# A change to a kernel

A Trainium2 kernel in raw Bass. Each change is traced through the code before it is run; then its result is given, and at the end why.

## The inputs

From the reference program:

~~~python
kernel_name = 'mk_adaln_d1_jaxref_r4_dd7f69'
_drawn_inputs = setup_inputs
def setup_inputs(seed: int=0):
    np.random.seed(seed)
    _w = jnp.asarray
    def _L0_attn_setup():
        import jax, jax.numpy as jnp
        import numpy as np
        BH = 32
        BW = 32
        key = jax.random.key(seed)
        k1, k2, k3, k4 = jax.random.split(key, 4)
        B, S, K, N = (2, 512, 1024, 1024)
        data = jax.random.normal(k1, (B, S, K), dtype=jnp.float32)
        weight = jax.random.normal(k2, (N, K), dtype=jnp.float32) * 0.02
        bias = jax.random.normal(k3, (N,), dtype=jnp.float32) * 0.02
        Nb, Kb = (N // BH, K // BW)
        block_on = jax.random.uniform(k4, (Nb, Kb)) < 0.3
        mask = jnp.repeat(jnp.repeat(block_on, BH, axis=0), BW, axis=1).astype(jnp.int32)
        return {'data': data, 'mask': mask, 'weight': weight, 'bias': bias}
    _L0_attn_in = _L0_attn_setup()
    def _L0_ffn_setup():
        import jax, jax.numpy as jnp
        import numpy as np
        D_MODEL = 1024
        D_FF = 2752
        def _dequant_matmul(x, w_int, s):
            w = w_int.astype(jnp.float32) * s
            return x @ w.T
        key = jax.random.key(seed)
        ks = jax.random.split(key, 7)
        x = jax.random.normal(ks[0], (4, 512, D_MODEL), dtype=jnp.float32)
        gate_w = jax.random.randint(ks[1], (D_FF, D_MODEL), -128, 128, dtype=jnp.int32)
        up_w = jax.random.randint(ks[2], (D_FF, D_MODEL), -128, 128, dtype=jnp.int32)
        down_w = jax.random.randint(ks[3], (D_MODEL, D_FF), -128, 128, dtype=jnp.int32)
        gate_s = jax.random.uniform(ks[4], (D_FF, 1), dtype=jnp.float32) * 0.01
        up_s = jax.random.uniform(ks[5], (D_FF, 1), dtype=jnp.float32) * 0.01
        down_s = jax.random.uniform(ks[6], (D_MODEL, 1), dtype=jnp.float32) * 0.01
        return {'x': x, 'gate_w': gate_w, 'gate_s': gate_s, 'up_w': up_w, 'up_s': up_s, 'down_w': down_w, 'down_s': down_s}
    _L0_ffn_in = _L0_ffn_setup()
    _L0_c = _w((lambda *s: np.random.randn(*s).astype(np.float32) * 0.05)(1, 1024))
    _L0_wmod = _w((lambda *s: np.random.randn(*s).astype(np.float32) * 0.05)(1024, 6 * 1024) * 1024 ** (-0.5))
    _d = {'L0_attn_data': _L0_attn_in['data'], 'L0_attn_mask': _L0_attn_in['mask'], 'L0_attn_weight': _L0_attn_in['weight'], 'L0_attn_bias': _L0_attn_in['bias'], 'L0_ffn_gate_w': _L0_ffn_in['gate_w'], 'L0_ffn_gate_s': _L0_ffn_in['gate_s'], 'L0_ffn_up_w': _L0_ffn_in['up_w'], 'L0_ffn_up_s': _L0_ffn_in['up_s'], 'L0_ffn_down_w': _L0_ffn_in['down_w'], 'L0_ffn_down_s': _L0_ffn_in['down_s'], 'L0_c': _L0_c, 'L0_wmod': _L0_wmod}
    _x0 = _d['L0_attn_data']
    _d['L0_attn_data'] = jax.random.normal(jax.random.fold_in(jax.random.key(seed), 1), (1, 2048, 1024), dtype=_x0.dtype)
    del _x0
    return _d
def setup_inputs(seed=0):
    import zlib
    import numpy as np
    out = dict(_drawn_inputs(seed))
    spreads = {}
    factors = {'L0_attn_bias': 7.937}
    for name, (base, spread) in spreads.items():
        noise = np.random.default_rng([zlib.crc32(name.encode()), seed]).standard_normal(out[name].shape)
        drawn = base * np.exp(spread * noise) if base else spread * noise
        out[name] = jnp.asarray(drawn.astype(out[name].dtype))
    for name, factor in factors.items():
        out[name] = (out[name] * factor).astype(out[name].dtype)
    return out
~~~

## The kernel

This version passes the check below. Parts that the changes do not touch are left out, as marked.

~~~python
from contextlib import ExitStack
import concourse.bass as bass
from concourse import mybir
F32 = mybir.dt.float32
F16 = mybir.dt.float16
I32 = mybir.dt.int32
ALU = mybir.AluOpType
ACT = mybir.ActivationFunctionType
AXX = mybir.AxisListType.X
P = 128
EPS = 1e-5
GATE_FLOOR = 0.25
def adaln_kernel(nc, data, mask, weight, bias, gate_w, gate_s, up_w, up_s, down_w, down_s, c_in, wmod, out):
    T, D = data.shape[1], data.shape[2]
    F = gate_w.shape[0]
    Q = 32
    A = P // Q
    KT = D // P
    KA = D // A
    NT = T // P
    H = 512
    FT = F // P
    FL = F - FT * P
    FA = FT * Q
    NF = FT + 1
    assert FL == P // 2 and NF % 2 == 0 and D == 2 * H and KA == KT * Q
    BT = H // P
    NB = T // H
    NQ = 4
    QB = D // Q // NQ
    FC = 3
    CF = FT // FC
    LO = 2048.0
    W_MAX = 128.0
    x_v = data.rearrange("o (n p) d -> (o n) p d", p=P)
    out_v = out.rearrange("o (n p) d -> (o n) p d", p=P)
    x1_d = nc.dram_tensor("x1_scratch", (NT, P, D), F32).ap()
    h_d = nc.dram_tensor("h_scratch", (NT, P, 2 * D), F16).ap()
    h_blk = h_d.rearrange("(b t) p e -> b p t e", t=BT)
    w_v = weight.rearrange("(q b j) (a k) -> q a j b k", q=NQ, j=Q, a=A)
    m_v = mask.rearrange("(q b j) (a k) -> q a j b k", q=NQ, j=Q, a=A)
# ... lines 42 to 46 left out
    with ExitStack() as ctx:
        ctx.enter_context(nc.allow_non_contiguous_dma(reason="the scales of the weights, once, 22 KB"))
        def sem(name):
            return ctx.enter_context(nc.semaphore(name))
        wgu = ctx.enter_context(nc.sbuf_tensor("wgu", [P, FT * 2 * D + D], F16))
        wgu_u = wgu[:, :].rearrange("p (u e) -> p u e", e=D)
        gbs = ctx.enter_context(nc.sbuf_tensor("gbs", [P, D], F32))
        small = ctx.enter_context(nc.sbuf_tensor("small", [P, 304], F32))
        WORK = nc.sbuf_bytes_remaining // 64 * 64
        work = ctx.enter_context(nc.sbuf_tensor("work", [P, WORK // 4], F32))
        top = [0, 0]
        def carve(phase, nbytes, dt=F32):
            o = top[phase]
            top[phase] = o + nbytes
            assert top[phase] <= WORK, (phase, top[phase], WORK)
            v = work[:, o // 4:(o + nbytes) // 4]
            return v if dt == F32 else v.bitcast(dt)
# ... lines 64 to 74 left out
        NS = 3
# ... lines 76 to 85 left out
        DC = A * CF * Q
# ... lines 87 to 89 left out
        wst = [pre[:, 2048 * k:2048 * (k + 1)] for k in range(2)]
        mst = [pre[:, 4096 + 2048 * k:4096 + 2048 * (k + 1)].bitcast(I32) for k in range(2)]
        NM = 3
        PIECE = KT * H
        mp = [pre[:, 8192 + PIECE * k:8192 + PIECE * (k + 1)] for k in range(NM)]
# ... lines 95 to 102 left out
        def cols(n):
            used[0] += n
            assert used[0] <= 304
            return small[:, used[0] - n:used[0]]
        cvec = cols(KT)
        csil = cols(KT)
        colm = cols(4 * KT)
        sgs = cols(NF)
        sus = cols(NF)
        msum = [cols(QB * KT) for _ in range(2)]
        bnst = [cols(12) for _ in range(2)]
        mv = [cols(2) for _ in range(2)]
        ve = [cols(1) for _ in range(2)]
        rstd = [cols(1) for _ in range(2)]
        mhalf = cols(1)
        eps = cols(1)
        one = cols(1)
        two = cols(1)
        bmx = cols(4)
        bma = cols(4)
        sc = cols(10)
        spare = cols(5)
        pA = ctx.enter_context(nc.psum_tensor("pA", [P, 4, H], F32))
        pB = ctx.enter_context(nc.psum_tensor("pB", [P, 4, H], F32))
        z1T, z2T = pB[:, 0:2, :], pB[:, 2:4, :]
        colp = pB[:, 2, 0:2 * KT]
        colp2 = pA[:, 3, 0:2 * KT]
        sump = pB[:, 3, 0:QB * KT]
        rowp = [pB[:, 2:4, :].rearrange("p h n -> p (h n)"),
                pB[:, 0:2, :].rearrange("p h n -> p (h n)")]
        consts_set = sem("consts_set")
        c_loaded = sem("c_loaded")
        silu_c_done = sem("silu_c_done")
        scales_loaded = sem("scales_loaded")
        bias_loaded = sem("bias_loaded")
        ds_loaded = sem("ds_loaded")
        piece_loaded = [sem(f"piece_loaded{k}") for k in range(NM)]
        dve_summed = sem("dve_summed")
        pool_summed = sem("pool_summed")
        piece_scaled = sem("piece_scaled")
        acc_used = sem("acc_used")
        cols2_copied = sem("cols2_copied")
        wm_loaded = [sem(f"wm_loaded{k}") for k in range(2)]
        mask_summed = sem("mask_summed")
        mask_total = sem("mask_total")
        mask_bits = sem("mask_bits")
        w_masked = sem("w_masked")
        w_turned = sem("w_turned")
        cols1_ready = sem("cols1_ready")
        cols2_ready = sem("cols2_ready")
        ga_ready = sem("ga_ready")
        gb_ready = sem("gb_ready")
        bounds_in = sem("bounds_in")
        bounds_out = sem("bounds_out")
        dve_step = sem("dve_step")
# ... lines 158 to 168 left out
        pair_free = sem("pair_free")
# ... lines 170 to 182 left out
        gu_done = sem("gu_done")
        silu_done = sem("silu_done")
        h2_done = sem("h2_done")
        h2hi_done = sem("h2hi_done")
        down_done = sem("down_done")
        down_read = sem("down_read")
        tmp_ready = sem("tmp_ready")
        scaled = sem("scaled")
        res_ready = sem("res_ready")
        x1_loaded = [sem(f"x1_loaded{k}") for k in range(4)]
        res_stored = [sem(f"res_stored{k}") for k in range(4)]
        PIECE_COUNT = [16 * (m // NM + 1) for m in range(12)]
        DVE_SUMMED = {0: 2, 1: 4, 2: 6, 3: 8, 4: 9, 5: 10, 6: 12, 8: 14, 10: 15}
        POOL_SUMMED = {7: 2, 9: 4, 11: 5}
        UNIT_INC = 16 * A
        ND = FC * (D // P) + 1
        primed = (h2_done, res_ready, dn_turned, dn_cast, down_read)
        PRIMED = 1
        NCONST = 12
        block = ctx.enter_context(nc.Block())
        class Tile:
            def __init__(self, j, o):
                self.j, self.o = j, o
                self.n, self.half, self.par = 2 * j + o, j + o // 2, o % 2
            def __add__(self, d):
                return Tile(self.j, self.o + d)
        LAST = NT - 1
        FIRST_LOOPED, PAIRS = 5, (NT - 8) // 2
        def static(t, lo, hi):
            return not isinstance(t.n, int) or lo <= t.n <= hi
        def each_tile(eng, step, first=0):
            for i in range(first, FIRST_LOOPED):
                step(Tile(0, i))
            with eng.Fori(0, PAIRS) as j:
                step(Tile(j, FIRST_LOOPED))
                step(Tile(j, FIRST_LOOPED + 1))
            for i in range(FIRST_LOOPED + 2 * PAIRS, NT + 1):
                step(Tile(0, i))
        def units(t):
            if static(t, 2, LAST):
                for s in range(NS):
                    r = NS * (t.o - 2) + s
                    yield s, 2 * NS * t.j + r, NS * t.j + r // 2, r % 2
            if not static(t, 0, LAST - 1) and static(t, 0, LAST):
                yield 0, NS * (NT - 2), FT, 0
        NU = 2 * FT + 1
        assert NS * (NT - 2) == 2 * FT
        def trailing(t):
            return {0: [], 1: [], 2: [], 3: [Tile(0, 0), Tile(0, 1)]}.get(t.n if isinstance(t.n, int) else None, [t + (-2)])
        def halves_of(v, h, src):
            if v in (2, 5):
                return [(acc[v][:, h * H:(h + 1) * H], src)]
            by_tile = acc[v].rearrange("p (c a i) -> p a c i", c=KT, a=A)
            return [(by_tile[:, 2 * h + k], src[:, k * KA:(k + 1) * KA].rearrange("p (c i) -> p c i", c=KT))
                    for k in range(A // 2)]
        def wait_summed(eng, m):
            if m in DVE_SUMMED:
                eng.wait_ge(dve_summed, DVE_SUMMED[m])
            else:
                eng.wait_ge(pool_summed, POOL_SUMMED[m])
        @block.sync
        def _(sp):
            def load_x(t):
                sp.dma_start(xt[t.par], x_v[t.n]).then_inc(x_loaded[t.par], 16)
            def load_piece(m):
                if m >= NM:
                    wait_summed(sp, m - NM)
                dst = mp[m % NM].rearrange("p (t n) -> p t n", t=KT)
                sp.dma_start(dst, mod_v[:, :, m * H:(m + 1) * H]).then_inc(piece_loaded[m % NM], 16)
            def load_units(t):
                for s, u, c, g in units(t):
                    if static(t, 3, NT):
                        sp.wait_ge(unit_turned, u - NS + 1)
                    dst = stg[s].rearrange("p (b k) -> p b k", b=A)
                    for a in range(A):
                        rows = slice(Q * a, Q * (a + 1))
                        if isinstance(c, int) and c == FT:
                            for gg in range(2):
                                sp.dma_start(dst[rows, 2 * gg:2 * gg + 2], gu_l[gg][a]).then_inc(unit_loaded[s], 16)
                        else:
                            sp.dma_start(dst[rows], gu_v[g][c, a]).then_inc(unit_loaded[s], 16)
            def load_quarter(q):
                if q >= 2:
                    sp.wait_ge(w_turned, q - 1)
                for a in range(A):
                    rows = slice(Q * a, Q * (a + 1))
                    sp.dma_start(mst[q % 2].rearrange("p (b k) -> p b k", b=QB)[rows], m_v[q, a])\
                      .then_inc(wm_loaded[q % 2], 16)
                    sp.dma_start(wst[q % 2].rearrange("p (b k) -> p b k", b=QB)[rows], w_v[q, a])\
                      .then_inc(wm_loaded[q % 2], 16)
            load_x(Tile(0, 0))
            load_piece(0)
            load_piece(1)
            load_x(Tile(0, 1))
            load_piece(2)
            load_piece(3)
            for q in range(NQ):
                load_quarter(q)
            load_piece(4)
            load_piece(5)
            for i in range(2):
                sp.wait_ge(x_copied, i + 1)
                sp.wait_ge(z_done[0], i + 1)
                load_x(Tile(0, i + 2))
            for m in range(6, 10):
                load_piece(m)
            def step(t):
                if static(t, 1, LAST - 3):
                    sp.wait_ge(z_done[0], t.n + 2)
                    sp.wait_ge(xg_ready, t.n + 2)
                    load_x(t + 3)
                if static(t, 1, LAST - 1):
                    load_units(t + 1)
                if isinstance(t.n, int) and t.n == 1:
                    load_piece(10)
                    load_piece(11)
            each_tile(sp, step, 1)
            sp.wait_ge(t_done[0], NT)
            sp.dma_start(ds, down_s.rearrange("n o -> o n").to_broadcast([P, D])).then_inc(ds_loaded, 16)
            def load_h(b):
                sp.dma_start(hT_in, h_blk[b].rearrange("p t e -> p t e")).then_inc(ht_loaded, 16)
# ... lines 304 to 309 left out
            def load_dn(v, dq, fq):
                sp.wait_ge(dn_turned, v + PRIMED)
                for a in range(A):
                    dst = dstg[Q * a:Q * (a + 1), 0:DC].rearrange("p (b k) -> p b k", b=A)
                    sp.dma_start(dst, dn_v[dq, fq, a]).then_inc(dn_loaded, 16)
# ... lines 315 to 322 left out
            G = 2 * BT
            def load_x1(b, g):
                if not isinstance(b, int) or b or g >= 4:
                    sp.wait_ge(res_stored[g % 4], 32 * b + 16 * (g // 4))
                sp.dma_start(io[g % 4], x1_d[BT * b + g // 2, :, (g % 2) * H:(g % 2 + 1) * H])\
                  .then_inc(x1_loaded[g % 4], 16)
            def store_block(b, last):
                for k in range(2):
                    sp.wait_ge(x1_stored[k], 16 * NT // 2)
# ... lines 332 to 351 left out
        def _(pool):
# ... lines 353 to 369 left out
            def link(*ins):
                for i in ins:
                    i.then_inc(pool_step, 1)
                steps[0] += len(ins)
                pool.wait_ge(pool_step, steps[0])
            def rstd_of(L, n):
                pool.wait_ge(mv_done[L], n + 1)
                pool.tensor_tensor(ve[L], mv[L][:, 1:2], eps, ALU.add).then_inc(ve_done[L], 1)
                pool.wait_ge(ve_done[L], n + 1)
                pool.tensor_tensor(rstd[L], ve[L], mhalf, ALU.pow).then_inc(rstd_done[L], 1)
            def add_bias(t):
                pool.wait_ge(x_loaded[t.par], 16 * t.half + 16)
                pool.tensor_tensor(xg[t.par], xt[t.par], gab, ALU.add).then_inc(xg_ready, 1)
            rstd_of(0, 0)
            pool.tensor_copy(xg[0], xt[0]).then_inc(x_copied, 1)
            rstd_of(0, 1)
            pool.tensor_copy(xg[1], xt[1]).then_inc(x_copied, 1)
            for q in range(NQ):
                pool.wait_ge(mask_bits, q + 1)
                w = wst[q % 2].rearrange("p (b i) -> p b i", i=Q)
                bits = msum[q % 2].rearrange("p (b o) -> p b o", o=1).to_broadcast([P, QB * KT, Q])
                pool.tensor_tensor(w, w, bits, ALU.mult).then_inc(w_masked, 1)
            def sum_right(v):
                pool.wait_ge(piece_scaled, v - 2)
                if v < 5:
                    pool.wait_ge(acc_used, v - 1)
                w = mp[(2 * v + 1) % NM].rearrange("p (t n) -> p t n", t=KT)
                n = KT // 2
                while n > 1:
                    link(pool.tensor_tensor(w[:, 0:n], w[:, 0:n], w[:, n:2 * n], ALU.add))
                    n //= 2
                for (dst, a), (_, b) in zip(halves_of(v, 1, w[:, 0]), halves_of(v, 1, w[:, 1])):
                    pool.tensor_tensor(dst, a, b, ALU.add).then_inc(pool_summed, 1)
            def lo_part(r):
                pool.wait_ge(hi_ready, r.n + 1)
                pool.tensor_tensor(hs[r.par][:, 1, :], hf, hs[r.par][:, 0, :], ALU.subtract).then_inc(lo_ready, 1)
                pool.wait_ge(lo_ready, r.n + 1)
                pool.dma_start(h_d[r.n], hs[r.par].rearrange("p s e -> p (s e)")).then_inc(h_stored[r.par], 16)
            def step(t):
                tile = t.n if isinstance(t.n, int) else None
                if tile == 3:
                    pool.wait_ge(bounds_in, 4)
                    pool.partition_all_reduce(bma, bmx, P, bass.bass_isa.ReduceOp.max).then_inc(bounds_out, 1)
                if static(t, 0, LAST - 2):
                    rstd_of(0, t.n + 2)
                if tile == 0:
                    pool.wait_ge(ga_ready, 1)
                    pool.wait_ge(x_copied, 2)
                    for i in range(2):
                        pool.tensor_tensor(xg[i], xg[i], gab, ALU.add).then_inc(xg_ready, 1)
                for r in trailing(t):
                    lo_part(r)
                if static(t, 0, LAST):
                    rstd_of(1, t.n)
                    pool.wait_ge(x1_ready, t.n + 1)
                if static(t, 0, LAST - 2):
                    add_bias(t + 2)
                if static(t, 0, LAST):
                    pool.dma_start(x1_d[t.n], x1[t.par]).then_inc(x1_stored[t.par], 16)
                if tile in (0, 1, 3):
                    sum_right({0: 3, 1: 4, 3: 5}[tile])
            each_tile(pool, step)
            lo_part(Tile(0, LAST))
            def finish(q, k, loaded):
                pool.wait_ge(down_read, q + 1 + PRIMED)
                pool.tensor_tensor(tmp, tmp, gbs[:, (k % 2) * H:(k % 2 + 1) * H], ALU.mult).then_inc(scaled, 1)
                pool.wait_ge(scaled, q + 1)
                pool.wait_ge(x1_loaded[k], loaded)
                pool.tensor_tensor(io[k], tmp, io[k], ALU.add).then_inc(res_ready, 1)
            pool.wait_ge(gb_ready, 1)
            with pool.Fori(0, 2 * NB) as r:
                for k in range(4):
                    finish(4 * r + k, k, 16 * r + 16)
        @block.scalar
        def _(act):
            act.wait_ge(consts_set, NCONST)
            act.dma_start(cvec, c_in.rearrange("o (p t) -> (o p) t", p=P)).then_inc(c_loaded, 16)
            act.wait_ge(c_loaded, 16)
            act.activation(csil, cvec, ACT.Silu).then_inc(silu_c_done, 1)
            wait_summed(act, 0)
            act.dma_start(gab, bias.rearrange("(o n) -> o n", o=1).to_broadcast([P, D])).then_inc(bias_loaded, 16)
            for s_in, s_col, r in ((gate_s, sgs, 0), (up_s, sus, P // 2)):
                for a in range(A):
                    src = s_in[FA * a:FA * (a + 1), :].rearrange("(c i) o -> i (c o)", i=Q)
                    act.dma_start(s_col[Q * a:Q * (a + 1), 0:FT], src).then_inc(scales_loaded, 16)
                act.dma_start(s_col[r:r + FL, FT:NF], s_in[FT * P:F, :]).then_inc(scales_loaded, 16)
            act.wait_ge(acc_used, 2)
            act.activation(colm[:, 0:KT], colp[:, 0:KT], ACT.Copy).then_inc(cols1_ready, 1)
            act.activation(colm[:, KT:2 * KT], colp[:, KT:2 * KT], ACT.Copy, bias=1.0).then_inc(cols1_ready, 1)
            act.wait_ge(cols1_ready, 2)
            def shift_scale(dst, src, L):
                for c in range(KT):
                    last = act.activation(dst[:, c, :], src[:, c, :], ACT.Identity,
                                          scale=colm[:, (2 * L + 1) * KT + c:(2 * L + 1) * KT + c + 1],
                                          bias=colm[:, 2 * L * KT + c:2 * L * KT + c + 1])
                return last
            z1T_c = z1T.rearrange("p h (c t) -> p (h c) t", t=P)
            z2T_c = z2T.rearrange("p h (c t) -> p (h c) t", t=P)
            hf_c = hf.rearrange("p (c t) -> p c t", c=KT)
            def turn_out(t):
                act.wait_ge(t_done[0], t.n + 1)
                if static(t, 2, NT):
                    act.wait_ge(attn_done, t.n - 1)
                shift_scale(hT1[t.par], z1T_c, 0).then_inc(hT1_ready, 1)
            turn_out(Tile(0, 0))
            def second_input(r):
                act.wait_ge(t_done[1], r.n + 1)
                if static(r, 1, NT):
                    act.wait_ge(lo_ready, r.n)
                shift_scale(hf_c, z2T_c, 1).then_inc(hf_ready, 1)
                act.wait_ge(hf_ready, r.n + 1)
                if static(r, 2, NT):
                    act.wait_ge(h_stored[r.par], 16 * r.half)
                act.activation(hs[r.par][:, 0, :], hf, ACT.Copy).then_inc(hi_ready, 1)
            def scale_right(v):
                m = 2 * v + 1
                act.wait_ge(piece_loaded[m % NM], PIECE_COUNT[m])
                w = mp[m % NM].rearrange("p (t n) -> p t n", t=KT)
                for t in range(KT):
                    last = act.activation(w[:, t], w[:, t], ACT.Copy, scale=csil[:, t:t + 1])
                last.then_inc(piece_scaled, 1)
            def step(t):
                tile = t.n if isinstance(t.n, int) else None
                if static(t, 0, LAST - 1):
                    turn_out(t + 1)
                if tile in (1, 2):
                    scale_right(tile + 2)
                if tile == 2:
                    act.wait_ge(w_turned, NQ)
                if tile == 3:
                    act.wait_ge(cols2_ready, 2)
                    second_input(Tile(0, 0))
                for s, u, c, g in units(t):
                    act.wait_ge(unit_turned, u + 1)
                    act.activation(wgu_u[:, 2 * c + g, :], trn[s], ACT.Copy).then_inc(unit_cast, 1)
                for r in trailing(t):
                    if tile != 3 or r.n:
                        second_input(r)
                if tile == 3:
                    scale_right(5)
                if tile == FIRST_LOOPED - 1:
                    wait_summed(act, 10)
                    wait_summed(act, 11)
            each_tile(act, step)
            def tile_out(n, c, k):
                act.wait_ge(gu_done, n + 1)
                act.wait_ge(h2_done, n + PRIMED)
                act.activation(silu, pA[:, 2 * k, :], ACT.Silu, scale=sgs[:, bass.ds(c, 1)]).then_inc(silu_done, 1)
                act.wait_ge(h2_done, n + 1 + PRIMED)
                act.activation(h2[:, 0, c, :], pA[:, 2 * k + 1, :], ACT.Copy, scale=1.0 / LO).then_inc(h2hi_done, 1)
            def last_tile_out(n):
                k, lo_h, up_h = 2 * ((NF - 1) % 2), slice(0, FL), slice(FL, P)
                act.wait_ge(gu_done, n + 1)
                act.wait_ge(h2_done, n + PRIMED)
                act.activation(silu[up_h], pA[lo_h, k, :], ACT.Silu, scale=sgs[lo_h, FT:NF]).then_inc(silu_done, 1)
                act.wait_ge(h2_done, n + 1 + PRIMED)
                act.activation(h2[lo_h, 0, FT, :], pA[up_h, k, :], ACT.Copy, scale=1.0 / LO)
                act.activation(h2[up_h, 0, FT, :], pA[up_h, k, :], ACT.Copy, scale=1.0 / LO).then_inc(h2hi_done, 1)
            def dn_out(v, dq, fq):
                act.wait_ge(dn_turned, v + 1 + PRIMED)
                dst = wd[:, CF * fq:CF * (fq + 1), bass.ds(P * dq, P)]
                act.activation(dst, dtrn[:, 0:DC].rearrange("p (c d) -> p c d", c=CF), ACT.Copy).then_inc(dn_cast, 1)
            def last_dn_out():
                act.wait_ge(dn_turned, ND + PRIMED)
                act.activation(wd[0:FL, FT, :], dtrn[0:FL, :], ACT.Copy)
                act.activation(wd[FL:P, FT, :], dtrn[FL:P, :], ACT.Copy, scale=1.0 / LO).then_inc(dn_cast, 1)
            def out_half(q, k):
                act.wait_ge(down_done, q + 1)
                act.wait_ge(res_ready, q + PRIMED)
                act.activation(tmp, pB[:, 2 * k, :], ACT.Copy).then_inc(tmp_ready, 1)
            def down_out(b):
                with act.Fori(0, BT) as ts:
                    for k in range(2):
                        out_half(2 * BT * b + 2 * ts + k, k)
# ... lines 544 to 569 left out
        def _(pe):
            def transpose(L, t):
                z, dst, taken = ((z1, z1T, hT1_ready), (z2, z2T, hf_ready))[L]
                zc = z.rearrange("p (c k) -> p c k", c=KT)
                pe.wait_ge(z_done[L], t.n + 1)
                if static(t, 1, NT):
                    pe.wait_ge(taken, t.n)
                for c in range(KT):
                    last = pe.transpose(dst[:, c // 4, (c % 4) * P:(c % 4 + 1) * P], zc[:, c], ident)
                last.then_inc(t_done[L], 1)
            def attend(t, h):
                if h == 0:
                    pe.wait_ge(hT1_ready, t.n + 1)
                    if static(t, 2, NT):
                        pe.wait_ge(pair_free, t.n - 1)
                for c in range(KT):
                    last = pe.matmul(pA[:, 2 * t.par + h, :], hT1[t.par][:, c, :], wT[:, c, h * H:(h + 1) * H],
                                     start=(c == 0), stop=(c == KT - 1))
                if h == 1:
                    last.then_inc(attn_done, 1)
            def columns(v, dst):
                for h in range(2):
                    wait_summed(pe, 2 * v + h)
                for c in range(KT):
                    last = pe.matmul(dst[:, c:c + 1], acc[v][:, P * c:P * (c + 1)], one, start=True, stop=True)
                last.then_inc(acc_used, 1)
            def gate_row(v, dst):
                for h in range(2):
                    wait_summed(pe, 2 * v + h)
                for h in range(2):
                    last = pe.matmul(dst[:, h * H:(h + 1) * H], two.to_broadcast([P, P]), acc[v][:, h * H:(h + 1) * H],
                                     start=True, stop=True)
                last.then_inc(acc_used, 1)
            def mask_total_of(q):
                pe.wait_ge(mask_summed, q + 1)
                pe.matmul(sump, blk1, msum[q % 2], start=True, stop=True).then_inc(mask_total, 1)
            pe.wait_ge(consts_set, NCONST)
            transpose(0, Tile(0, 0))
            for v in range(2):
                columns(v, colp[:, KT * v:KT * (v + 1)])
            mask_total_of(0)
            transpose(0, Tile(0, 1))
            mask_total_of(1)
            mask_total_of(2)
            pe.wait_ge(w_turned, NQ // 2)
            attend(Tile(0, 0), 0)
            mask_total_of(3)
            attend(Tile(0, 1), 0)
            pe.wait_ge(w_turned, NQ)
            attend(Tile(0, 0), 1)
            gate_row(2, rowp[0])
            transpose(0, Tile(0, 2))
            attend(Tile(0, 1), 1)
            def step(t):
                tile = t.n if isinstance(t.n, int) else None
                if static(t, 0, LAST):
                    attend(t, 0)
                if tile == 3:
                    for v in (3, 4):
                        columns(v, colp2[:, KT * (v - 3):KT * (v - 2)])
                if static(t, 0, LAST - 1):
                    transpose(0, t + 1)
                if tile == LAST:
                    gate_row(5, rowp[1])
                if tile != 3:
                    transpose(1, t + (-2))
                if tile == 3:
                    pe.wait_ge(cols2_copied, 1)
                if static(t, 0, LAST):
                    attend(t, 1)
                if tile == 3:
                    transpose(1, Tile(0, 1))
            each_tile(pe, step, 2)
            def gate_up(b, n, c, k):
                pe.wait_ge(ht_loaded, 16 * b + 16)
                pe.wait_ge(pair_free, NT + n - 1)
                for g in range(2):
                    for kc in range(KT):
                        for s in range(2):
                            last = pe.matmul(pA[:, 2 * k + g, :], wgu_u[:, 2 * c + g, P * kc:P * (kc + 1)], hT[:, s, kc],
                                             start=(kc == 0 and s == 0), stop=(kc == KT - 1 and s == 1))
                last.then_inc(gu_done, 1)
            def last_gate_up(n):
                pe.wait_ge(pair_free, NT + n - 1)
                for kc in range(KT):
                    for s in range(2):
                        last = pe.matmul(pA[:, 2 * ((NF - 1) % 2), :], wgu_u[:, 2 * FT, P * kc:P * (kc + 1)], hT[:, s, kc],
                                         start=(kc == 0 and s == 0), stop=(kc == KT - 1 and s == 1))
                last.then_inc(gu_done, 1)
            def down(b, ts, k):
                q = 2 * BT * b + 2 * ts + k
                pe.wait_ge(pair_free, NT + NF * b + FT)
                for c in range(FT):
                    for s in range(2):
                        pe.matmul(pB[:, 2 * k + s, :], h2[:, s, c, bass.ds(P * ts, P)], wd[:, c, k * H:(k + 1) * H],
                                  start=(c == 0), stop=(c == FT - 1 and s == 1))
                pe.wait_ge(pair_free, NT + NF * b + NF)
                pe.matmul(pB[:, 2 * k, :], h2[:, 0, FT, bass.ds(P * ts, P)], wd[:, FT, k * H:(k + 1) * H],
                          start=False, stop=True).then_inc(down_done, 1)
                pe.wait_ge(down_read, q + PRIMED)
# ... lines 670 to 690 left out
        def _(dve):
            steps = [0]
            def link(*ins):
                for i in ins:
                    i.then_inc(dve_step, 1)
                steps[0] += len(ins)
                dve.wait_ge(dve_step, steps[0])
            def stats(L, n, src):
                for h in range(2):
                    dve.bn_stats(bnst[L][:, 6 * h:6 * h + 6], src[:, h * H:(h + 1) * H])
                dve.drain()
                dve.bn_aggr(mv[L], bnst[L]).then_inc(mv_done[L], 1)
            def normalise(L, t):
                z, src = ((z1, xt[t.par]), (z2, x1[t.par]))[L]
                dve.wait_ge(rstd_done[L], t.n + 1)
                if static(t, 1, NT):
                    dve.wait_ge(t_done[L], t.n)
                dve.tensor_scalar(z.rearrange("p (c a i) -> p a c i", c=KT, a=A),
                                  src.rearrange("p (a c i) -> p a c i", c=KT, a=A),
                                  mv[L][:, 0:1], rstd[L], ALU.subtract, ALU.mult).then_inc(z_done[L], 1)
            def norm1(t):
                dve.wait_ge(x_loaded[t.par], 16 * t.half + 16)
                stats(0, t.n, xt[t.par])
                normalise(0, t)
            def residual(t):
                dve.wait_ge(attn_done, t.n + 1)
                if static(t, 2, NT):
                    dve.wait_ge(x1_stored[t.par], 16 * t.half)
                ps = pA[:, 2 * t.par:2 * t.par + 2, :].rearrange("p h n -> p (h n)")
                dve.tensor_tensor(x1[t.par], ps, ga, ALU.mult).then_inc(pair_free, 1)
                dve.wait_ge(pair_free, t.n + 1)
                dve.wait_ge(xg_ready, t.n + 1)
                dve.tensor_tensor(x1[t.par], x1[t.par], xg[t.par], ALU.add).then_inc(x1_ready, 1)
                dve.wait_ge(x1_ready, t.n + 1)
                stats(1, t.n, x1[t.par])
            def turn_units(t):
                for s, u, c, g in units(t):
                    dve.wait_ge(unit_loaded[s], UNIT_INC * (t.n - 1) if not (isinstance(c, int) and c == FT)
                                else UNIT_INC * (NT - 2) + 2 * UNIT_INC)
                    if static(t, 3, NT):
                        dve.wait_ge(unit_cast, u - NS + 1)
                    dve.transpose(trn[s].rearrange("p (c b i) -> p c b i", c=KT, b=A),
                                  stg[s].rearrange("p (b c i) -> p c b i", b=A, c=KT)).then_inc(unit_turned, 1)
            def clamp_gate(dst, tmp_row, src):
                link(dve.tensor_scalar(tmp_row, src, 0.0, -0.5, ALU.is_ge, ALU.add))
                link(dve.tensor_scalar(dst.bitcast(I32), src.bitcast(I32), 0x7FFFFFFF, None, ALU.bitwise_and))
                link(dve.scalar_tensor_tensor(out=dst, in0=dst, scalar=2 * GATE_FLOOR, in1=tmp_row,
                                              op0=ALU.max, op1=ALU.mult))
            def sum_half(v, h):
                m = 2 * v + h
                dve.wait_ge(piece_loaded[m % NM], PIECE_COUNT[m])
                if v in (2, 3, 4):
                    dve.wait_ge(acc_used, v - 1)
                w = mp[m % NM].rearrange("p (t n) -> p t n", t=KT)
                link(*[dve.tensor_scalar(dst, src, csil[:, 0:1], None, ALU.mult) for dst, src in halves_of(v, h, w[:, 0])])
                for t in range(1, KT):
                    sums = [dve.scalar_tensor_tensor(out=dst, in0=src, scalar=csil[:, t:t + 1], in1=dst,
                                                     op0=ALU.mult, op1=ALU.add) for dst, src in halves_of(v, h, w[:, t])]
                    if t < KT - 1:
                        link(*sums)
                for i in sums:
                    i.then_inc(dve_summed, 1)
            def mask_sums(q):
                dve.wait_ge(wm_loaded[q % 2], 2 * A * 16 * (q // 2 + 1))
                dve.tensor_reduce(msum[q % 2], mst[q % 2].rearrange("p (b i) -> p b i", i=Q), AXX, ALU.add)\
                   .then_inc(mask_summed, 1)
            dve.wait_ge(consts_set, NCONST)
            norm1(Tile(0, 0))
            norm1(Tile(0, 1))
            dve.wait_ge(silu_c_done, 1)
            for m in range(4):
                sum_half(m // 2, m % 2)
            mask_sums(0)
            for q in range(NQ):
                dve.wait_ge(mask_total, q + 1)
                dve.tensor_scalar(msum[q % 2], sump, 0.0, None, ALU.is_gt).then_inc(mask_bits, 1)
                if q + 1 < NQ:
                    mask_sums(q + 1)
                dve.wait_ge(w_masked, q + 1)
                dve.transpose(wT[:, :, QB * Q * q:QB * Q * (q + 1)].rearrange("p c (b i) -> p c b i", i=Q),
                              wst[q % 2].rearrange("p (b c i) -> p c b i", b=QB, c=KT)).then_inc(w_turned, 1)
            for h in range(2):
                sum_half(2, h)
            def gate_a():
                dve.wait_ge(acc_used, 3)
                clamp_gate(ga, x1[1], rowp[0])
                dve.wait_ge(bias_loaded, 16)
                dve.tensor_tensor(gab, gab, ga, ALU.mult).then_inc(ga_ready, 1)
                dve.wait_ge(ga_ready, 1)
            def scales():
# ... lines 781 to 783 left out
                link(dve.tensor_copy(s_b, colp2[:, 0:KT]))
                dve.tensor_scalar(one_cb, colp2[:, KT:2 * KT], 1.0, None, ALU.add).then_inc(cols2_copied, 1)
                dve.wait_ge(cols2_copied, 1)
                for k, v in enumerate((one_cb, s_b, sgs, sus)):
# ... lines 788 to 793 left out
                def power(bound, p, s, inv):
                    link(dve.tensor_scalar(bound, bound, 2.0 ** -60, 2.0 ** 60, ALU.max, ALU.min))
                    link(dve.tensor_scalar(p.bitcast(I32), bound.bitcast(I32), 0x7F800000, None, ALU.bitwise_and))
                    link(dve.tensor_scalar(s.bitcast(I32), p.bitcast(I32), -1.0, float((2 * 127 + 14) << 23),
                                           ALU.mult, ALU.add))
                    link(dve.tensor_scalar(inv, p, 2.0 ** -14, None, ALU.mult))
# ... lines 800 to 807 left out
                link(dve.tensor_scalar(sus, sus, i1, s2, ALU.mult, ALU.mult))
                dve.tensor_scalar(one_cb, one_cb, s1, None, ALU.mult).then_inc(cols2_ready, 1)
                dve.tensor_scalar(s_b, s_b, s1, None, ALU.mult).then_inc(cols2_ready, 1)
            def gate_b():
                dve.wait_ge(acc_used, 6)
                clamp_gate(gbs[:, :], sgn, rowp[1])
                dve.wait_ge(ds_loaded, 16)
                dve.scalar_tensor_tensor(out=gbs[:, :], in0=gbs[:, :], scalar=sc[:, 9:10], in1=ds,
                                         op0=ALU.mult, op1=ALU.mult).then_inc(gb_ready, 1)
            def step(t):
                tile = t.n if isinstance(t.n, int) else None
                late_units = tile in (2, 3)
                if tile == 3:
                    scales()
                if not late_units:
                    turn_units(t)
                if static(t, 0, LAST - 2):
                    norm1(t + 2)
                if tile == 0:
                    gate_a()
                if static(t, 1, NT):
                    normalise(1, t + (-1))
                if static(t, 0, LAST):
                    residual(t)
                if late_units:
                    turn_units(t)
                if tile in (0, 1, 3):
                    sum_half({0: 3, 1: 4, 3: 5}[tile], 0)
            each_tile(dve, step)
            gate_b()
            def tile_out(n, c, k):
                dve.wait_ge(silu_done, n + 1)
                up = pA[:, 2 * k + 1, :]
                dve.scalar_tensor_tensor(out=up, in0=up, scalar=sus[:, bass.ds(c, 1)], in1=silu, op0=ALU.mult, op1=ALU.mult)\
                   .then_inc(h2_done, 1)
                dve.wait_ge(h2_done, n + 1 + PRIMED)
                dve.wait_ge(h2hi_done, n + 1)
                dve.scalar_tensor_tensor(out=h2[:, 1, c, :], in0=h2[:, 0, c, :], scalar=-LO, in1=up,
                                         op0=ALU.mult, op1=ALU.add).then_inc(pair_free, 1)
            def last_tile_out(n):
                up_h = slice(FL, P)
                dve.wait_ge(silu_done, n + 1)
                up = pA[up_h, 2 * ((NF - 1) % 2), :]
                dve.scalar_tensor_tensor(out=up, in0=up, scalar=sus[up_h, FT:NF], in1=silu[up_h], op0=ALU.mult,
                                         op1=ALU.mult).then_inc(h2_done, 1)
                dve.wait_ge(h2_done, n + 1 + PRIMED)
                dve.wait_ge(h2hi_done, n + 1)
                dve.scalar_tensor_tensor(out=h2[up_h, 0, FT, :], in0=h2[up_h, 0, FT, :], scalar=-LO, in1=up,
                                         op0=ALU.mult, op1=ALU.add).then_inc(pair_free, 1)
            def turn_dn(v):
                dve.wait_ge(dn_loaded, A * 16 * (v + 1))
                dve.wait_ge(dn_cast, v + PRIMED)
                dve.transpose(dtrn[:, 0:DC].rearrange("p (c b i) -> p c b i", c=CF, b=A),
                              dstg[:, 0:DC].rearrange("p (b c i) -> p c b i", b=A, c=CF)).then_inc(dn_turned, 1)
            def down_out(b):
                with dve.Fori(0, BT) as ts:
                    for k in range(2):
                        dve.wait_ge(tmp_ready, 2 * BT * b + 2 * ts + k + 1)
                        dve.scalar_tensor_tensor(out=tmp, in0=pB[:, 2 * k + 1, :], scalar=1.0 / LO, in1=tmp,
                                                 op0=ALU.mult, op1=ALU.add).then_inc(down_read, 1)
            tile_out(0, 0, 0)
            tile_out(1, 1, 1)
# ... lines 870 to 889 left out
_INS = ['L0_attn_data', 'L0_attn_mask', 'L0_attn_weight', 'L0_attn_bias', 'L0_ffn_gate_w', 'L0_ffn_gate_s',
        'L0_ffn_up_w', 'L0_ffn_up_s', 'L0_ffn_down_w', 'L0_ffn_down_s', 'L0_c', 'L0_wmod']
def kernel(**inputs):
# ... lines 893 to 897 left out
    for name in _INS:
        a = np.ascontiguousarray(inputs[name])
        arrays[f"in_{name}"] = a
        args.append(nc.dram_tensor(f"in_{name}", a.shape, mybir.dt.from_np(a.dtype), kind="ExternalInput").ap())
    shape = np.asarray(inputs['L0_attn_data']).shape
    out = nc.dram_tensor("out_0", shape, F32, kind="ExternalOutput").ap()
# ... lines 904 to 907 left out
~~~

## The check

Each version is built for the chip and then run in the instruction-level simulator with its race detector on. The run must end, and the outputs must be finite and agree with the reference within bounds. A version can fail by a data race, a semaphore race, a deadlock, NaN or inf, wrong values, a read of memory that it has not written, or a refusal by the build. The simulator fills memory that was never written with NaN and refuses most reads of bytes that still belong to an earlier tile.

## Change 1, to the kernel above

~~~diff
--- before.py
+++ after.py
@@ -126,7 +126,7 @@
         pB = ctx.enter_context(nc.psum_tensor("pB", [P, 4, H], F32))
         z1T, z2T = pB[:, 0:2, :], pB[:, 2:4, :]
         colp = pB[:, 2, 0:2 * KT]
-        colp2 = pA[:, 3, 0:2 * KT]
+        colp2 = pA[:, 1, 0:2 * KT]
         sump = pB[:, 3, 0:QB * KT]
         rowp = [pB[:, 2:4, :].rearrange("p h n -> p (h n)"),
                 pB[:, 0:2, :].rearrange("p h n -> p (h n)")]
@@ -142,7 +142,8 @@
         piece_scaled = sem("piece_scaled")
         acc_used = sem("acc_used")
         cols2_copied = sem("cols2_copied")
-        wm_loaded = [sem(f"wm_loaded{k}") for k in range(2)]
+        m_loaded = [sem(f"m_loaded{k}") for k in range(2)]
+        w_loaded = [sem(f"w_loaded{k}") for k in range(2)]
         mask_summed = sem("mask_summed")
         mask_total = sem("mask_total")
         mask_bits = sem("mask_bits")
@@ -192,8 +193,8 @@
         x1_loaded = [sem(f"x1_loaded{k}") for k in range(4)]
         res_stored = [sem(f"res_stored{k}") for k in range(4)]
         PIECE_COUNT = [16 * (m // NM + 1) for m in range(12)]
-        DVE_SUMMED = {0: 2, 1: 4, 2: 6, 3: 8, 4: 9, 5: 10, 6: 12, 8: 14, 10: 15}
-        POOL_SUMMED = {7: 2, 9: 4, 11: 5}
+        DVE_SUMMED = {0: 2, 2: 4, 3: 6, 4: 7, 5: 8, 6: 10, 8: 12, 10: 13}
+        POOL_SUMMED = {1: 2, 7: 4, 9: 6, 11: 7}
         UNIT_INC = 16 * A
         ND = FC * (D // P) + 1
         primed = (h2_done, res_ready, dn_turned, dn_cast, down_read)
@@ -228,7 +229,7 @@
         NU = 2 * FT + 1
         assert NS * (NT - 2) == 2 * FT
         def trailing(t):
-            return {0: [], 1: [], 2: [], 3: [Tile(0, 0), Tile(0, 1)]}.get(t.n if isinstance(t.n, int) else None, [t + (-2)])
+            return {0: [], 1: [], 2: [], 3: [Tile(0, 0)], 4: [Tile(0, 1), Tile(0, 2)]}.get(t.n if isinstance(t.n, int) else None, [t + (-2)])
         def halves_of(v, h, src):
             if v in (2, 5):
                 return [(acc[v][:, h * H:(h + 1) * H], src)]
@@ -263,13 +264,17 @@
                             sp.dma_start(dst[rows], gu_v[g][c, a]).then_inc(unit_loaded[s], 16)
             def load_quarter(q):
                 if q >= 2:
+                    sp.wait_ge(mask_summed, q - 1)
+                for a in range(A):
+                    rows = slice(Q * a, Q * (a + 1))
+                    sp.dma_start(mst[q % 2].rearrange("p (b k) -> p b k", b=QB)[rows], m_v[q, a])\
+                      .then_inc(m_loaded[q % 2], 16)
+                if q >= 2:
                     sp.wait_ge(w_turned, q - 1)
                 for a in range(A):
                     rows = slice(Q * a, Q * (a + 1))
-                    sp.dma_start(mst[q % 2].rearrange("p (b k) -> p b k", b=QB)[rows], m_v[q, a])\
-                      .then_inc(wm_loaded[q % 2], 16)
                     sp.dma_start(wst[q % 2].rearrange("p (b k) -> p b k", b=QB)[rows], w_v[q, a])\
-                      .then_inc(wm_loaded[q % 2], 16)
+                      .then_inc(w_loaded[q % 2], 16)
             load_x(Tile(0, 0))
             load_piece(0)
             load_piece(1)
@@ -384,14 +389,9 @@
             pool.tensor_copy(xg[0], xt[0]).then_inc(x_copied, 1)
             rstd_of(0, 1)
             pool.tensor_copy(xg[1], xt[1]).then_inc(x_copied, 1)
-            for q in range(NQ):
-                pool.wait_ge(mask_bits, q + 1)
-                w = wst[q % 2].rearrange("p (b i) -> p b i", i=Q)
-                bits = msum[q % 2].rearrange("p (b o) -> p b o", o=1).to_broadcast([P, QB * KT, Q])
-                pool.tensor_tensor(w, w, bits, ALU.mult).then_inc(w_masked, 1)
             def sum_right(v):
-                pool.wait_ge(piece_scaled, v - 2)
-                if v < 5:
+                pool.wait_ge(piece_scaled, {0: 1, 3: 2, 4: 3, 5: 4}[v])
+                if v in (3, 4):
                     pool.wait_ge(acc_used, v - 1)
                 w = mp[(2 * v + 1) % NM].rearrange("p (t n) -> p t n", t=KT)
                 n = KT // 2
@@ -400,6 +400,13 @@
                     n //= 2
                 for (dst, a), (_, b) in zip(halves_of(v, 1, w[:, 0]), halves_of(v, 1, w[:, 1])):
                     pool.tensor_tensor(dst, a, b, ALU.add).then_inc(pool_summed, 1)
+            sum_right(0)
+            for q in range(NQ):
+                pool.wait_ge(mask_bits, q + 1)
+                pool.wait_ge(w_loaded[q % 2], A * 16 * (q // 2 + 1))
+                w = wst[q % 2].rearrange("p (b i) -> p b i", i=Q)
+                bits = msum[q % 2].rearrange("p (b o) -> p b o", o=1).to_broadcast([P, QB * KT, Q])
+                pool.tensor_tensor(w, w, bits, ALU.mult).then_inc(w_masked, 1)
             def lo_part(r):
                 pool.wait_ge(hi_ready, r.n + 1)
                 pool.tensor_tensor(hs[r.par][:, 1, :], hf, hs[r.par][:, 0, :], ALU.subtract).then_inc(lo_ready, 1)
@@ -446,6 +453,15 @@
             act.dma_start(cvec, c_in.rearrange("o (p t) -> (o p) t", p=P)).then_inc(c_loaded, 16)
             act.wait_ge(c_loaded, 16)
             act.activation(csil, cvec, ACT.Silu).then_inc(silu_c_done, 1)
+            def scale_right(v):
+                m = 2 * v + 1
+                act.wait_ge(piece_loaded[m % NM], PIECE_COUNT[m])
+                w = mp[m % NM].rearrange("p (t n) -> p t n", t=KT)
+                for t in range(KT):
+                    last = act.activation(w[:, t], w[:, t], ACT.Copy, scale=csil[:, t:t + 1])
+                last.then_inc(piece_scaled, 1)
+            act.wait_ge(silu_c_done, 1)
+            scale_right(0)
             wait_summed(act, 0)
             act.dma_start(gab, bias.rearrange("(o n) -> o n", o=1).to_broadcast([P, D])).then_inc(bias_loaded, 16)
             for s_in, s_col, r in ((gate_s, sgs, 0), (up_s, sus, P // 2)):
@@ -481,13 +497,6 @@
                 if static(r, 2, NT):
                     act.wait_ge(h_stored[r.par], 16 * r.half)
                 act.activation(hs[r.par][:, 0, :], hf, ACT.Copy).then_inc(hi_ready, 1)
-            def scale_right(v):
-                m = 2 * v + 1
-                act.wait_ge(piece_loaded[m % NM], PIECE_COUNT[m])
-                w = mp[m % NM].rearrange("p (t n) -> p t n", t=KT)
-                for t in range(KT):
-                    last = act.activation(w[:, t], w[:, t], ACT.Copy, scale=csil[:, t:t + 1])
-                last.then_inc(piece_scaled, 1)
             def step(t):
                 tile = t.n if isinstance(t.n, int) else None
                 if static(t, 0, LAST - 1):
@@ -496,15 +505,13 @@
                     scale_right(tile + 2)
                 if tile == 2:
                     act.wait_ge(w_turned, NQ)
-                if tile == 3:
-                    act.wait_ge(cols2_ready, 2)
-                    second_input(Tile(0, 0))
                 for s, u, c, g in units(t):
                     act.wait_ge(unit_turned, u + 1)
                     act.activation(wgu_u[:, 2 * c + g, :], trn[s], ACT.Copy).then_inc(unit_cast, 1)
+                if tile == 3:
+                    act.wait_ge(cols2_ready, 2)
                 for r in trailing(t):
-                    if tile != 3 or r.n:
-                        second_input(r)
+                    second_input(r)
                 if tile == 3:
                     scale_right(5)
                 if tile == FIRST_LOOPED - 1:
@@ -624,21 +631,24 @@
                 tile = t.n if isinstance(t.n, int) else None
                 if static(t, 0, LAST):
                     attend(t, 0)
-                if tile == 3:
-                    for v in (3, 4):
-                        columns(v, colp2[:, KT * (v - 3):KT * (v - 2)])
                 if static(t, 0, LAST - 1):
                     transpose(0, t + 1)
                 if tile == LAST:
                     gate_row(5, rowp[1])
-                if tile != 3:
+                if tile == 4:
+                    transpose(1, Tile(0, 1))
+                elif tile != 3:
                     transpose(1, t + (-2))
-                if tile == 3:
+                if tile == 4:
                     pe.wait_ge(cols2_copied, 1)
                 if static(t, 0, LAST):
                     attend(t, 1)
                 if tile == 3:
-                    transpose(1, Tile(0, 1))
+                    pe.wait_ge(pair_free, 3)
+                    for v in (3, 4):
+                        columns(v, colp2[:, KT * (v - 3):KT * (v - 2)])
+                if tile == 4:
+                    transpose(1, Tile(0, 2))
             each_tile(pe, step, 2)
             def gate_up(b, n, c, k):
                 pe.wait_ge(ht_loaded, 16 * b + 16)
@@ -751,15 +761,16 @@
                 for i in sums:
                     i.then_inc(dve_summed, 1)
             def mask_sums(q):
-                dve.wait_ge(wm_loaded[q % 2], 2 * A * 16 * (q // 2 + 1))
+                dve.wait_ge(m_loaded[q % 2], A * 16 * (q // 2 + 1))
                 dve.tensor_reduce(msum[q % 2], mst[q % 2].rearrange("p (b i) -> p b i", i=Q), AXX, ALU.add)\
                    .then_inc(mask_summed, 1)
             dve.wait_ge(consts_set, NCONST)
             norm1(Tile(0, 0))
+            dve.wait_ge(silu_c_done, 1)
+            sum_half(0, 0)
             norm1(Tile(0, 1))
-            dve.wait_ge(silu_c_done, 1)
-            for m in range(4):
-                sum_half(m // 2, m % 2)
+            for h in range(2):
+                sum_half(1, h)
             mask_sums(0)
             for q in range(NQ):
                 dve.wait_ge(mask_total, q + 1)
~~~

### Trace

1. Hunks in order.
   - `colp2` moves from `pA[:, 3]` to `pA[:, 1]`.
   - `wm_loaded` becomes `m_loaded` and `w_loaded`.
   - `DVE_SUMMED` and `POOL_SUMMED` are renumbered, and piece 1 goes to Pool.
   - `trailing` changes for tiles 3 and 4.
   - `load_quarter` loads the mask after `mask_summed`, the weight after `w_turned`.
   - Pool runs `sum_right(0)` before the mask loop, which gains a `w_loaded` wait.
   - Act runs `scale_right(0)` early, and the second inputs of tiles 3 and 4 shift.
   - PE moves `columns(3)` and `columns(4)` after `attend(t, 1)` of tile 3, and moves the transposes of z2.
   - DVE drops `sum_half(0, 1)` and interleaves `sum_half(0, 0)` with `norm1`.

2. Counts. `halves_of` yields 2 views for v in 0, 1, 3, 4 and 1 view for 2, 5. DVE order is m=0 (2), 2 (4), 3 (6), 4 (7), 5 (8), 6 (10), 8 (12), 10 (13). Pool order is 1 (2), 7 (4), 9 (6), 11 (7). Both tables match. `piece_scaled` runs v=0:1, 3:2, 4:3, 5:4, which matches the dict.

3. Piece slots. `load_piece(3)` waits for piece 0 and `load_piece(4)` for piece 1 (pool 2). SP order is pieces 0, 1, x1, 2, 3, quarters, 4, 5. DVE does piece 0, then `norm1(1)`, which needs x1, loaded without any gate. `norm1(Tile(0,1))` calls `normalise`, which waits `rstd_done[0] >= 2` and `t_done[0] >= 1`. PE does `transpose(0, Tile(0,0))` first, after `z_done` 1. Pool's `rstd_of(0, 1)` precedes `sum_right(0)`. This closes without a cycle.

4. Does `scale_right(0)` race with anything? Its piece is m=1, slot 1, `piece_loaded[1] >= 16`. Slot 1 is next refilled by piece 4, after `pool_summed >= 2`. Pool's adds in `sum_right(0)` are linked down to n=1: folds at 4 and 2, then rows 0 and 1. The `acc_used` wait is skipped for v=0. Is acc[0] free? DVE previously wrote it with no wait, so its bytes need no earlier release, unless they overlap xg or xt; the carve lines are left out. DVE's previous writes of acc[0] right followed both norm1 calls. Pool now writes after both `x_copied` copies, and DVE writes the left half before `norm1(1)`. If acc[0] lay over xt[1] or z1, that would conflict, but in the passing version acc[0] was already written unwaited while the z1 of norm1(1) and xt[1] still had readers, PE's `transpose(0, Tile(0, 1))` and Pool's `tensor_copy(xg[1], xt[1])`. Both are ruled out.

5. Act's `csil` read: `act.wait_ge(silu_c_done, 1)` orders it. Act then does `wait_summed(act, 0)` and loads `gab`, probably over space tied to piece 0's reader; that wait is on DVE 2, unchanged. `piece_loaded[1] >= 16` against a later increment: piece 4 cannot be issued before Pool has consumed piece 1, so the wait is unambiguous.

6. Does `piece_loaded[0] >= 16` for piece 0 meet piece 3's increment? Piece 3 waits for `dve_summed` 2, so no. Piece 2 uses slot 2 and piece 5 waits for `dve_summed >= 4`, after piece 2. Piece 6 waits m=3 (6), 7 waits m=4 (7), 8 waits 8, 9 waits 10, 10 waits pool 4, 11 waits 12. All follow the last reader.

7. Mask loads. `mst[0]` for q=2 waits `mask_summed >= 1`; reader `mask_sums(0)` is done. The `m_loaded[0]` wait for q=2 is 128 and four DMAs of 16 give 64 per quarter. The weight load waits `w_turned >= 1`, the transpose of q=0. Pool waits `w_loaded[0]` at 64 then 128. DVE's transpose reads wst after `w_masked`, which covers the load through Pool. Could the semaphore `m_loaded[0] >= 64` be met by q=2's DMAs? Those are issued after `mask_summed >= 1`. Closed. For q=3, the SP waits `mask_summed >= 2`, incremented in the loop at q=0, before `w_turned` 1. Order on SP: quarter 2 mask, wait `w_turned` 1, then quarter 3. DVE at q=1 then calls `mask_sums(2)`, needing only quarter 2. No cycle.

8. msum reuse: `mask_sums(q+2)` writes `msum[q % 2]` after `w_masked >= q+1` in DVE order (q=2 issues in iteration 1, after the `w_masked >= 1` of iteration 0). PE read of it precedes `mask_total`. Unchanged.

9. PE prologue: `columns(0)` waits DVE 2 and Pool 2; `columns(1)` waits `dve_summed` 4 and 6. Pool reaches 2 with Act and SP inputs and, for the `rstd_of` calls before `sum_right(0)`, DVE's `mv_done[0]` up to 2 from `norm1(0)` and `norm1(1)`; Act needs piece 1 and `silu_c_done`. No cycle. DVE between: m=2, 3 need pieces 2, 3, ungated beyond piece 0.

   acc[0] is reused by acc[3] probably; DVE `sum_half(2, h)` waits `acc_used >= 1` and `sum_half(3, 0)` waits 2. Pool's `sum_right(3)` waits 2. Same as before. Does `dve_summed` ordering matter for Pool's half? PE waits both before `acc_used`.

10. `colp2` in bank pA 1. Tile parity: `attend(t, h)` writes bank `2*par + h`, so bank 1 is even tiles, h=1. At tile 3 step on PE: attend(3,0) bank 2, transpose(0,4), attend(3,1) bank 3, wait `pair_free >= 3` meaning residual(2) has read banks 0 and 1, then columns(3), (4) into bank 1. Next attend(4,0) writes bank 0 with `pair_free >= 3`; transpose(0,5); transpose(1,1); wait `cols2_copied`; attend(4,1) bank 1. DVE's reads of `colp2` in `scales()` precede `cols2_copied`, `link` orders the first copy. `pair_free` at this stage counts one per residual, so 3 means tiles 0 to 2. No collision.

11. Does DVE reach those? `scales()` runs at the head of tile 3. Its wait lines are partly left out (781 to 783); presumably a wait on `acc_used` 5. PE before columns: attend(3,0) needs `hT1_ready >= 4` and `pair_free >= 2`; transpose(0,4) needs `z_done[0] >= 5`, produced by DVE `norm1(t+2)` at t=2. Good. attend(3,1) needs nothing new. `pair_free` 3 comes from residual(2), in DVE step 2, which precedes `scales`. residual(2) needs `attn_done >= 3`, from PE step 2. columns(4) needs `sum_half(4,0)` at DVE tile 1 and Pool `sum_right(4)` at its tile 1. Good.

12. PE step 3 has no transpose of z2. Which z2 transposes happen? Step 2: transpose(1, 0). DVE: normalise(1, t-1) at t=1 for tile 0 (no wait), at t=2 tile 1 waits `t_done[1] >= 1`, at t=3 tile 2 waits `t_done[1] >= 2`. PE's transpose(1, Tile(0,1)) is now in step 4, after attend(4,0) and transpose(0,5). transpose(0,5) waits `z_done[0] >= 6`, given by DVE norm1(5) at t=3, before normalise(1,2) in step 3. attend(4,0) needs `hT1_ready >= 5`: Act turn_out(4) at its step 3, needing `t_done[0] >= 5` and `attn_done >= 3`. PE transpose(1,1) needs `hf_ready >= 1`: Act second_input(0) at step 3, after units of tile 3 and `cols2_ready`.

13. Units of tile 3 on Act wait `unit_turned` up to 6. On DVE, tile 3 is a late unit: `turn_units` comes after `normalise(1, 2)` and `residual(3)`. So DVE at step 3 blocks at normalise(1, Tile 2) on `t_done[1] >= 2`. That needs PE transpose(1,1), which waits `taken` = `hf_ready >= t.n` = 1. `hf_ready` 1 comes from Act's second_input(0), now placed after the units loop at tile 3: `for s, u, c, g in units(t): act.wait_ge(unit_turned, u + 1)`. For tile 3, u = 3, 4, 5, so the waits are 4, 5, 6. `unit_turned` 4 comes from DVE turn_units(3), after normalise(1,2). That suggests a cycle.

14. Is normalise index right? `normalise(1, t + (-1))` at t=3 gives Tile 2; `static(t,1,NT)` holds, so `dve.wait_ge(t_done[1], 2)`. `t_done[1]` is incremented only in `transpose(1, ...)`: tile 0 at PE step 2 gives 1, tile 1 only at PE step 4. DVE's `unit_turned` after tile 2 stands at 3. `late_units = tile in (2, 3)` is unchanged, so no earlier turn supplies 4. `hf_ready` is incremented only in `second_input`. In the old order Act ran second_input(0) ahead of the units, and PE transposed tile 1 at the end of step 3.

15. The cycle: DVE waits `t_done[1] >= 2`; PE waits `hf_ready >= 1`; Act waits `unit_turned >= 4`; DVE must pass its wait to turn unit 3. The queues run in order and none of these waits has another source. The left-out part of `scales` lies before this point on DVE and its visible code holds no turn of units.

16. Other places: the `trailing` shift on Pool makes lo_part(0) at 3 and 1, 2 at 4, consistent with Act. Nothing earlier raises a race. The first failure forecast is the three-engine cycle at tile 3, certain on every schedule.

Verdict before the run: it deadlocks (chance of passing: 4 in 100).

### Result

The version deadlocked.

~~~text
DeadlockException: Deadlock detected!
simulate(): machine quiescent with 45 timeline(s) still parked — deadlock:
  core 0 I-1069: parked on SemWait { wait: SyncWait { sync_type: semaphore, id: 159, ant_name: Some("unit_turned"), wait_mode: sem_ge_imm, wait_value: Some(4), wait_reg: None }, receive_overhead_ns: 8 }
  core 0 I-154: parked on SemWait { wait: SyncWait { sync_type: semaphore, id: 159, ant_name: Some("unit_turned"), wait_mode: sem_ge_imm, wait_value: Some(4), wait_reg: None }, receive_overhead_ns: 0 }
  core 0 I-1859: parked on SemWait { wait: SyncWait { sync_type: semaphore, id: 151, ant_name: Some("hf_ready"), wait_mode: sem_ge_imm, wait_value: Some(1), wait_reg: None }, receive_overhead_ns: 29 }
[cut]
~~~

## Why change 1 failed

Another version passed the same check. Against the failing version:

~~~diff
--- before.py
+++ after.py
@@ -505,13 +505,15 @@
                     scale_right(tile + 2)
                 if tile == 2:
                     act.wait_ge(w_turned, NQ)
+                if tile == 3:
+                    act.wait_ge(cols2_ready, 2)
+                    second_input(Tile(0, 0))
                 for s, u, c, g in units(t):
                     act.wait_ge(unit_turned, u + 1)
                     act.activation(wgu_u[:, 2 * c + g, :], trn[s], ACT.Copy).then_inc(unit_cast, 1)
-                if tile == 3:
-                    act.wait_ge(cols2_ready, 2)
-                for r in trailing(t):
-                    second_input(r)
+                if tile != 3:
+                    for r in trailing(t):
+                        second_input(r)
                 if tile == 3:
                     scale_right(5)
                 if tile == FIRST_LOOPED - 1:
~~~

The change moved `second_input(Tile(0, 0))` on Act from before the units loop of tile 3 to after it.

- **Act:** it therefore first waits `unit_turned, u + 1` with u = 3, which is the parked value 4.
- **DVE:** tile 3 is in `late_units`, so it turns unit 3 only after `normalise(1, t + (-1))`. For Tile 2 that waits `t_done[1] >= 2`.
- **PE:** the second increment comes from `transpose(1, Tile(0, 1))`. That call waits `taken` = `hf_ready >= 1`, the parked value of I-1859.
- **Closing the cycle:** only `second_input` raises `hf_ready`, and Act has not reached it.

SP is a bystander: at t = 3, `load_units(t + 1)` has u = 6 and waits 6 - 3 + 1 = 4. The DVE wait is in the cut part of the message, so that link comes from the code.

In the passing kernel, `second_input(Tile(0, 0))` before the loop protected the same late turn. The repair puts `cols2_ready, 2` and that call back there, and `if tile != 3` prevents a second call. This cures the cycle.

The deciding rule comes from the code: in-order streams must not wait in a ring. A chip would hang too (not run), since the Trainium skill's page on debugging hangs lists an unsatisfiable set of semaphore waits as a cause.

The trace in hindsight. The forecast was right. Step 13 decided it, and step 14 checked that `t_done[1]` stands at 1 and `unit_turned` at 3 when the ring closes. The result shows the waits at 4 and at `hf_ready` 1. Step 4 rests on the carve lines left out, and step 5 guesses with "probably over space tied to piece 0's reader". Step 11 presumes the `acc_used` wait inside `scales`, and step 9 presumes that acc[3] reuses acc[0]. The passing version keeps the moved `colp2`, the counts and the split loads, so the doubts closed in steps 2 to 11 did not fail the check.

To carry over. When a change moves work that raises a semaphore behind a wait on the same engine, follow that wait through the other engines' in-order streams. See whether it needs the increment just delayed, above all at special-cased trips such as `late_units`.
